# A change to a kernel

A Trainium2 kernel in raw Bass. Each change is traced through the code before it is run; then its result is given, and at the end why.

## The inputs

From the reference program:

~~~python
kernel_name = 'mk_flamingo_gated_d2_seqx_r4_9dbcd0'
~~~

The reference program's inputs, by name, type and shape:

~~~text
x: float32 [8, 512, 256]
ctx_1024: float32 [8, 512, 256]
g_xattn: float32 [2]
g_ffn: float32 [2]
L0_xattn_gamma_media: float32 [256]
L0_xattn_beta_media: float32 [256]
L0_xattn_gamma_lat: float32 [256]
L0_xattn_beta_lat: float32 [256]
L0_xattn_Wq: float32 [256, 1024]
L0_xattn_bq: float32 [1024]
L0_xattn_Wkv: float32 [256, 2048]
L0_xattn_bkv: float32 [2048]
L0_xattn_Wo: float32 [1024, 256]
L0_xattn_bo: float32 [256]
L0_ffn_Wg: float32 [256, 16]
L0_ffn_w1: float32 [16, 256, 1024]
L0_ffn_w2: float32 [16, 1024, 256]
L1_xattn_w_q: float32 [256, 256]
L1_xattn_w_k: float32 [256, 256]
L1_xattn_w_v: float32 [256, 256]
L1_xattn_w_o: float32 [256, 256]
L1_ffn_gate_w: float32 [8, 256]
L1_ffn_gate_bias: float32 [8]
L1_ffn_w1: float32 [8, 512, 256]
L1_ffn_w2: float32 [8, 256, 512]
L1_ffn_w3: float32 [8, 512, 256]
L1_ffn_sw1: float32 [512, 256]
L1_ffn_sw2: float32 [256, 512]
L1_ffn_sw3: float32 [512, 256]
~~~

## The kernel

This version passes the check below. Parts that the changes do not touch are left out, as marked.

~~~python
from contextlib import ExitStack
import numpy as np
import concourse.bass as bass
from concourse import mybir
ALU = mybir.AluOpType
ACT = mybir.ActivationFunctionType
AX = mybir.AxisListType
F32 = mybir.dt.float32
F32R = mybir.dt.float32r
I32 = mybir.dt.int32
P = 128
B, S, D = 8, 512, 256
TB = S // P
NT = B * TB
DC = D // P
BANK = 512
EPS = 1e-5
H0, DH0 = 8, 128
INNER = H0 * DH0
# ... lines 20 to 25 left out
def known(v, value):
    return isinstance(v, int) and v == value
def flat(ap):
    n = len(ap.shape) - 1
    names = "abcd"[:n]
    return ap.rearrange(f"p {' '.join(names)} -> p ({' '.join(names)})") if n > 1 else ap
# ... lines 32 to 37 stand in the diff
        def sb(name, shape, dt=F32):
            return ctx.enter_context(nc.sbuf_tensor("a_" + name, shape, dt))
        def sem(name):
            return ctx.enter_context(nc.semaphore("a_" + name))
# ... lines 42 to 44 left out
        wo = [sb("wo_hi", [P, H0, D], F32R), sb("wo_lo", [P, H0, D], F32R)]
        affine = sb("affine", [P, 4, D])
        bias = sb("bias", [P, H0, 3])
# ... lines 48 to 65 left out
        row_sum = sb("row_sum", [P, 2, TB])
        inv_sum = sb("inv_sum", [P, 2, TB])
        prob = sb("prob", [P, TB, KV0])
        turned = sb("turned", [P, KV0])
# ... lines 70 to 78 stand in the diff
        cleared = sem("cleared")
        w_load = [sem("w_load_A"), sem("w_load_B")]
        w_split = sem("w_split")
        big_hi = sem("big_hi")
# ... lines 83 to 89 left out
        pj_full = sem("pj_full")
        pj_out = sem("pj_out")
        hi_done = sem("hi_done")
        s_full = sem("s_full")
# ... lines 94 to 106 stand in the diff
        acc_init = sem("acc_init")
        stored = sem("stored")
        (x_d, ctx_d, g_x, g_f, gm, bm, gl, bl, wq_d, bq_d, wkv_d, bkv_d, wo_d, bo_d) = t_in
        xv = x_d.rearrange("b (t p) d -> p b t d", p=P)
        cv = ctx_d.rearrange("b (t p) d -> p b t d", p=P)
        x1v = x1_dram.rearrange("b (t p) d -> p b t d", p=P)
        wq_v = wq_d.rearrange("(c p) (h d) -> p h c d", p=P, d=DH0)
        wk_v = wkv_d[:, 0:INNER].rearrange("(c p) (h d) -> p h c d", p=P, d=DH0)
# ... lines 115 to 120 stand in the diff
        def by_query(side, qt):
            return side[:, :, qt * P:(qt + 1) * P].rearrange("p k (a j) -> p k a j", a=4)
        def from_blocks(view):
            return view.rearrange("p (a k j) -> p k a j", a=4, k=KT0)
        def at(v4, i):
            return v4[:, bass.ds(i, 1)].rearrange("p o t d -> p (o t) d")
        FIRST = (("pro", 2), ("pro", 3), ("qk", 0), ("pro", 0), ("pro", 1), ("qk", 1), ("qk", 2))
        def plan(b, hp, par):
            n = 8 * b + 2 * hp + par
            if par == 0:
                steps = "scores0 turn3 qk0 qk1 scores1 tr0 fin0 tr1 scores2 fin1 hi0 scores3 qk2 v0 v1 hi1 v2 out0 turn2 v3 out1"
            elif hp == 1 and b:
                steps = "scores0 turn3 qk0 zt0 scores1 tr0 fin0 tr1 scores2 fin1 hi0 zt1 scores3 lg0 qk1 qk2 out0 turn2 hi1 out1"
            elif hp == 2 and b:
                steps = "scores0 turn3 qk0 scores1 tr0 fin0 tr1 scores2 fin1 hi0 cn0 scores3 qk1 qk2 out0 turn2 hi1 out1"
            elif hp < 3:
                steps = "scores0 turn3 qk0 scores1 tr0 fin0 tr1 scores2 fin1 hi0 scores3 qk1 qk2 out0 turn2 hi1 out1"
            elif b < B - 1:
# ... lines 139 to 159 stand in the diff
            if n:
                FIN_DONE[n - 1] = START[n] + uses.index(("fin", 1)) + 1
# ... lines 162 to 168 stand in the diff
            return kT[part][:, par, (j - 1) * S:j * S]
        block = ctx.enter_context(nc.Block())
        def batches(eng, pair):
            for b in range(B):
# ... lines 173 to 175 left out
        def _(sp):
            dma = nc.sync.dma_start
            def load_x(b):
                dma(x_in[:, TB:, :], at(xv, b)).then_inc(x_load, 16)
            def load_ctx(b):
                dma(x_in[:, 0:TB, :], at(cv, b)).then_inc(x_load if b else media_affine, 16)
            def load_w(n, h, par):
                dma(w_stage[:, par, 0], at(wq_v, h)).then_inc(w_load[par], 16)
                dma(w_stage[:, par, 1], at(wk_v, h)).then_inc(w_load[par], 16)
# ... lines 185 to 220 left out
            def regroup(n, t):
                sp.wait_ge(block_turned, 2 * n + t + 1)
                dma(blocks_dram[t], turned[:] if t == 0 else prob[:, 0, :]).then_inc(turned_out, 16)
# ... lines 224 to 227 left out
            def step(b, hp, par):
                n, h = 8 * b + 2 * hp + par, (2 * hp + par + 4) % H0
# ... lines 230 to 236 left out
                if (hp, par) == (0, 1):
                    if b:
                        sp.wait_ge(pj_out, OUT_DONE[8 * b - 1])
                        dma(at(x1v, b - 1), x_acc[:, (b - 1) % 2]).then_inc(stored, 16)
# ... lines 241 to 251 left out
        def _(pool):
            g = nc.gpsimd
            K.fill(nc, pool)
            for i, value in enumerate((-0.5, EPS, DH0 ** -0.5, 0.0)):
# ... lines 256 to 262 left out
            def split_w(n, par, after):
                done = 4 + 2 * n + 5 * (1 + min((n + 2) // 8, B - 1))
                pool.wait_ge(w_load[par], after)
                if not (isinstance(n, int) and n < 2):
# ... lines 267 to 317 left out
            def low(n, t):
                pool.wait_ge(turned_hi, 2 * n + t + 1)
                g.tensor_tensor(by_query(pT[1], t), from_blocks(staged[t]), by_query(pT[0], t).bitcast(F32), ALU.subtract).then_inc(turned_lo, 1)
# ... lines 321 to 344 left out
        def _(act):
# ... lines 346 to 355 left out
            def use_bank(use, u, bank, n, par, b):
                kind, j = use
                src = pj[:, bank, :]
                if not highs(use):
                    return
                if use == ("qk", 0) and n < 0:
                    act.wait_ge(set_up, 2)
                act.wait_ge(pj_full, u + 1)
                if kind == "qk":
                    i = min(j, 1)
# ... lines 366 to 394 stand in the diff
                    a(flat(wv[0][:]), wv_in, ACT.Copy).then_inc(big_hi, 1)
            def step(b, hp, par):
                n = 8 * b + 2 * hp + par
                u = START[n]
                late = None
                steps = [at for at in plan(b, hp, par) if at[0] != "tr"]
                for (kind, j), following in zip(steps, steps[1:] + [None]):
                    if kind == "scores" and following[0] not in ("fin", "scores"):
                        late = j
# ... lines 404 to 431 stand in the diff
            def lo(out, ps, hi_ap, bias_ap=None):
                if bias_ap is None:
                    return ve.tensor_tensor(out, ps, hi_ap.bitcast(F32), ALU.subtract)
                return ve.scalar_tensor_tensor(out, ps, bias_ap, hi_ap.bitcast(F32), ALU.add, ALU.subtract)
            def use_bank(use, u, k, bank, n, par, b):
                kind, j = use
                src = pj[:, bank, :]
                if highs(use):
                    dve.wait_ge(hi_done, k + 1)
                else:
                    dve.wait_ge(pj_full, u + 1)
                if kind == "qk":
                    i = min(j, 1)
# ... lines 445 to 450 stand in the diff
                    lo(kvT[1][:, c, span], src, kvT[0][:, c, span]).then_inc(pj_out, 1)
                elif kind == "out":
                    if j == 0:
                        dve.wait_ge(pj_out, u)
                        dve.wait_ge(acc_init, (n - 1) // 8 + 1)
                        dve.wait_ge(inv_done, n)
                    for t in range(2):
                        tile = x_acc[:, (n - 1) // 8 % 2, 2 * j + t]
                        last = ve.scalar_tensor_tensor(tile, src[:, t * D:(t + 1) * D], inv_sum[:, 1 - par, 2 * j + t:2 * j + t + 1], tile, ALU.mult, ALU.add)
                    last.then_inc(pj_out, 1)
                elif kind == "tb":
                    dve.wait_ge(loaded, 16 * N_CONST)
                    ve.tensor_tensor(tbo[:], tbo[:], src[:, 0:D], ALU.add).then_inc(pj_out, 1)
                    dve.wait_ge(pj_out, u + 1)
                    dve.wait_ge(big_hi, 1)
                    ve.tensor_scalar(tbo[:], tbo[:], tg[:, 0:1], None, ALU.mult).then_inc(set_up, 1)
                elif kind == "zt":
                    if n // 8 == 1 and j == 0:
                        dve.wait_ge(cleared, N_CLEARED)
                    ve.tensor_copy(zT[:, j], src).then_inc(pj_out, 1)
                elif kind == "lg":
                    ve.tensor_copy(flat(route.logits[:]), src[:, 0:TB * E0]).then_inc(pj_out, 1)
                elif kind == "cn":
# ... lines 474 to 485 stand in the diff
                    dve.wait_ge(turned_lo, 2 * n - 1)
                elif t == 1:
                    dve.wait_ge(block_turned, 2 * n + 1)
                out = turned[:] if t == 0 else prob[:, 0, :]
                ve.transpose(out.rearrange("p (c k j) -> p k c j", c=4, k=KT0),
                             prob[:, t, :].rearrange("p (k c j) -> p k c j", k=KT0, c=4)).then_inc(block_turned, 1)
# ... lines 492 to 494 left out
            def invert_sums(n, par):
                dve.wait_ge(exp_done, 4 * n + 4)
# ... lines 497 to 507 left out
            def statistics(b, part):
                T = 2 * TB
                if part == 0:
                    dve.wait_ge(x_load, 32 * b + 16)
                for t in ((0, 1, 2), (3, 4, 5), (6, 7))[part]:
# ... lines 513 to 517 left out
                if part < 2:
# ... lines 519 to 550 left out
            first_statistics(0)
            rescale(0, (4, 5, 6, 7))
            dve.wait_ge(aggr_done, 2 * TB)
            centre((0, 1, 2, 3))
# ... lines 555 to 565 stand in the diff
                if n:
                    invert_sums(n - 1, 1 - par)
                ahead = b < B - 1
                late = None
                for kind, j in plan(b, hp, par):
                    if kind == "hi":
                        continue
                    if kind == "pro" and j == 2:
                        late = (kind, j)
                        continue
# ... lines 576 to 590 stand in the diff
                        if at == (0, 0) and b or at == (0, 1) and not b:
                            init_acc(b)
                        elif at == (0, 1) and b:
                            route_measure(route, dve, b - 1)
                        elif at == (1, 0) and ahead:
                            statistics(b + 1, 0)
                        elif at == (1, 1) and ahead:
                            statistics(b + 1, 2)
                        elif at == (2, 0) and b:
                            dve.wait_ge(pj_out, ROUTED[("lg", 0), b - 1])
                            route_relate(route, dve, b - 1)
                        elif at == (3, 0) and b:
                            dve.wait_ge(pj_out, ROUTED[("cn", 0), b - 1])
                            route_add_up(route, dve, b - 1)
                    elif after == ("scores", 2):
                        if at == (0, 1) and not b:
                            dve.wait_ge(big_hi, 3)
                            ve.scalar_tensor_tensor(flat(wo[1][:]), wo_in, tg[:, 0:1], flat(wo[0][:]).bitcast(F32), ALU.mult, ALU.subtract).then_inc(wo_lo_done, 1)
                        elif at == (0, 1):
                            route_normalise(route, dve, b - 1)
                        elif at == (1, 0) and ahead:
                            statistics(b + 1, 1)
                        elif at == (2, 0) and b:
                            route_number(route, dve, b - 1)
                            route_choose(route, dve, b - 1)
                        elif at == (3, 0) and b:
                            route_number_rows(route, dve, b - 1)
                    elif after == ("scores", 3):
                        if at == (3, 1) and b:
                            route_locate(route, dve, b - 1)
                            route_keep(route, dve, b - 1)
            def pair(b, hp):
                step(b, hp, 0)
                step(b, hp, 1)
# ... lines 625 to 643 stand in the diff
                    last = mm3(t, pj[:, bank, :], v[0][:, kt, d], v[1][:, kt, d], pT[0][:, kt, :], pT[1][:, kt, :], kt == 0, kt == KT0 - 1)
                return last
# ... lines 646 to 651 stand in the diff
                    pe.wait_ge(wv_lo_done, 1)
                elif kind == "tb":
                    pe.wait_ge(loaded, 16 * N_CONST)
                    pe.wait_ge(wo_load, 16)
                elif kind == "out" and j == 0:
                    pe.wait_ge(wo_lo_done, 1)
                    pe.wait_ge(pj_out, FIN_DONE[n - 1])
                elif kind == "lg":
# ... lines 660 to 665 stand in the diff
                    span = (slice(S, KV0), slice(0, S), slice(S, KV0))[j]
                    for c in range(DC):
                        last = mm3(t, dst, wqk[0][:, 1 - par, min(j, 1), c], wqk[1][:, 1 - par, min(j, 1), c],
                                   kvT[0][:, c, span], kvT[1][:, c, span], c == 0, c == DC - 1)
                elif kind == "v":
                    for kt in (2 * j, 2 * j + 1):
                        for c in range(DC):
                            two = slice(hp * 256, hp * 256 + 256) if isinstance(hp, int) else bass.ds(hp * 256, 256)
                            last = mm3(t, dst[:, (kt % 2) * 256:(kt % 2) * 256 + 256],
                                       kvT[0][:, c, kt * P:(kt + 1) * P], kvT[1][:, c, kt * P:(kt + 1) * P],
                                       wv[0][:, c, two], wv[1][:, c, two], c == 0, c == DC - 1)
                elif kind == "pro":
# ... lines 678 to 683 stand in the diff
                        last = mm3(t, dst[:, (tt % 2) * D:(tt % 2) * D + D], oT[0][:, q], oT[1][:, q],
                                   wo[0][:, (n - 1) % H0], wo[1][:, (n - 1) % H0], True, True)
                elif kind == "tb":
                    for h in range(H0):
                        last = t.matmul(dst[:, 0:D], bias[:, h, 2:3].to_broadcast([P, P]), wo_in.rearrange("p (h n) -> p h n", n=D)[:, h],
                                        start=h == 0, stop=h == H0 - 1)
                elif kind == "zt":
                    last = route_turn(route, pe, dst, j, n // 8 - 1)
                elif kind == "lg":
                    last = route_score(route, dst, zT)
                elif kind == "cn":
                    last = route_count(route, pe, dst, n // 8 - 1)
                else:
                    last = finish(n - 1, 1 - par, bank, j)
                if is_use(use):
                    last.then_inc(pj_full, 1)
            def scores(n, qt, par):
                if not (isinstance(n, int) and 4 * n + qt < 2):
                    pe.wait_ge(exp_done, 4 * n + qt - 1)
                for half in range(2):
                    span = slice(half * S, (half + 1) * S)
# ... lines 705 to 727 stand in the diff
                pe.wait_ge(pj_out, KEYS_DONE[n])
                for kind, j in plan(b, hp, par):
                    if kind in ("tr", "hi"):
# ... lines 731 to 751 stand in the diff
CT0 = C0 // P
FAR = 1 << 20
def each_batch(eng, batch):
    batch(0)
# ... lines 756 to 759 left out
def pick_cols(table, b, n):
    return table[:, n * b:n * b + n] if isinstance(b, int) else table[:, bass.ds(n * b, n)]
# ... lines 762 to 765 left out
def normalise_and_score(nc, name, x_dram, wg_d, E, K, mv, z, x, ffn, logits):
    with ExitStack() as ctx:
        def sb(n, shape, dt=F32):
            return ctx.enter_context(nc.sbuf_tensor(name + n, shape, dt))
        def sem(n):
            return ctx.enter_context(nc.semaphore(name + n))
# ... lines 772 to 774 left out
        ps_t = ctx.enter_context(nc.psum_tensor(name + "T", [P, 2, DC, BANK], F32))
        ps_l = ctx.enter_context(nc.psum_tensor(name + "logit", [E, 2, BANK], F32))
        ps_b = ctx.enter_context(nc.psum_tensor(name + "back", [P, 2, BANK], F32))
# ... lines 778 to 780 left out
        z_ready, t_full, t_out = sem("z_ready"), sem("t_full"), sem("t_out")
# ... lines 782 to 808 left out
        def _(act):
            def batch(b, i, par):
                if b >= 2:
                    act.wait_ge(l_full, b - 1)
                for c in range(DC):
                    act.wait_ge(t_full, DC * b + c + 1)
                    nc.scalar.activation(yT[:, par, c, :], ps_t[:, par, c, :], ACT.Copy).then_inc(t_out, 1)
                if b:
                    keep_turned(b - 1, 1 - par)
            def keep_turned(b, par):
# ... lines 819 to 821 left out
                nc.scalar.activation(lT[:, par, :], ps_l[:, par, :], ACT.Copy).then_inc(l_out, 1)
# ... lines 823 to 825 left out
        def _(pe):
            t_ = nc.tensor
            def score(b, par):
                pe.wait_ge(t_out, DC * b + DC)
# ... lines 830 to 834 left out
            def turn_logits(b, par):
# ... lines 836 to 838 left out
                for t in range(TB):
                    last = t_.transpose(ps_b[:, par, t * E:(t + 1) * E], lT[:, par, t * P:(t + 1) * P], K.ident[0:E, 0:E])
                last.then_inc(b_full, 1)
            def batch(b, i, par):
                pe.wait_ge(z_ready, TB * b + TB)
                if b >= 2:
                    pe.wait_ge(t_out, DC * (b - 1))
                for c in range(DC):
                    for t in range(TB):
                        last = t_.transpose(ps_t[:, par, c, t * P:(t + 1) * P], z[:, TB * b + t, c * P:(c + 1) * P], K.ident[:])
                    last.then_inc(t_full, 1)
# ... lines 850 to 912 left out
class Route:
    def __init__(self, nc, ctx, K, tg, z, x_acc, wg_d, rows_d, route_row, route_w):
        def sb(name, shape, dt=F32):
            return ctx.enter_context(nc.sbuf_tensor("r_" + name, shape, dt))
        def sem(name):
            return ctx.enter_context(nc.semaphore("r_" + name))
# ... lines 919 to 928 left out
        self.step, self.rstd_ready, self.exp_done, self.scattered = sem("step"), sem("rstd_ready"), sem("exp_done"), sem("scattered")
# ... lines 930 to 992 left out
def route_keep(r, dve, b):
# ... lines 994 to 998 left out
    dve.wait_ge(r.exp_done, b + 1)
# ... lines 1000 to 1008 left out
def route_scatter(r, pool, b):
    pool.wait_ge(r.step, route_done(r, "row_i", b))
    for t in range(TB):
        at = bass.IndirectOffsetOnAxis(ap=r.row_i[:, TB * b + t:TB * b + t + 1], axis=0)
        r.nc.gpsimd.indirect_dma_start(r.rows_d, at, r.z[:, t, :], None, bounds_check=E0 * C0 - 1, oob_is_err=False).then_inc(r.scattered, 16)
def route_exponentials(r, act, b):
    act.wait_ge(r.step, route_done(r, "rel", b))
    r.nc.scalar.activation(flat(r.ex[:]), flat(r.rel[:]), ACT.Exp).then_inc(r.exp_done, 1)
# ... lines 1017 to 1019 left out
        last = r.nc.tensor.transpose(dst[:, t * P:(t + 1) * P], r.z[:, t, c * P:(c + 1) * P], r.K.ident[:])
# ... lines 1021 to 1032 left out
def layer0_experts(nc, route, x1_dram, d_in, w1_d, w2_d, d_out, K):
    with ExitStack() as ctx:
        def sb(name, shape, dt=F32):
            return ctx.enter_context(nc.sbuf_tensor("e_" + name, shape, dt))
        def sem(name):
            return ctx.enter_context(nc.semaphore("e_" + name))
        def psum(name, banks):
            return ctx.enter_context(nc.psum_tensor("e_" + name, [P, banks, BANK], F32))
        HB = FT0 // 2
# ... lines 1042 to 1048 left out
        ps_h, ps_t, ps_o = psum("h", HB), psum("t", 1), psum("o", 1)
        w1_load, w2_load, row_load, stored = ([sem(f"{n}{p}") for p in range(2)] for n in ("w1_load", "w2_load", "row_load", "stored"))
        w1_hi, w1_lo, w2_hi, w2_lo = sem("w1_hi"), sem("w1_lo"), sem("w2_hi"), sem("w2_lo")
        t_full, t_hi, t_out = sem("t_full"), sem("t_hi"), sem("t_out")
# ... lines 1053 to 1058 left out
        def steps(eng, step):
# ... lines 1060 to 1071 left out
        def _(sp):
# ... lines 1073 to 1078 left out
            def step(e, i, par):
                if not early(e, 2):
                    sp.wait_ge(t_full, e - 1)
# ... lines 1082 to 1114 left out
        def _(act):
            a = nc.scalar.activation
            def split_w1(e, i, par):
# ... lines 1118 to 1120 left out
                a(flat(w1[0][:, par]), flat(w1_in[:, par]), ACT.Copy).then_inc(w1_hi, 1)
            def split_w2(e, i, par):
# ... lines 1123 to 1125 left out
                a(flat(w2[0][:, par]), flat(w2_in[:, par]), ACT.Copy).then_inc(w2_hi, 1)
            def rows_hi(e, par):
                act.wait_ge(t_full, e + 1)
                a(flat(rT[0][:, par]), ps_t[:, 0, :], ACT.Copy).then_inc(t_hi, 1)
# ... lines 1130 to 1148 left out
        def _(dve):
            ve = nc.vector
            def rows_lo(e, par):
                dve.wait_ge(t_hi, e + 1)
                ve.tensor_tensor(flat(rT[1][:, par]), ps_t[:, 0, :], flat(rT[0][:, par]).bitcast(F32), ALU.subtract).then_inc(t_out, 1)
# ... lines 1154 to 1161 left out
            def step(e, i, par):
                for j in range(HB):
                    dve.wait_ge(h_hi, HB * e + j + 1)
                    part = slice(2 * j, 2 * j + 2)
# ... lines 1166 to 1196 left out
        def _(pe):
            t_ = nc.tensor
            def turn_rows(e, i, par):
                pe.wait_ge(row_load[par], 16 * i + 16)
                if not known(e, 0):
                    pe.wait_ge(t_out, e)
# ... lines 1203 to 1205 left out
                last.then_inc(t_full, 1)
            def first_product(e, par):
                pe.wait_ge(t_out, e + 1)
# ... lines 1209 to 1249 left out
def layer1_attention(nc, x1_dram, ctx_d, wqT_d, wkT_d, wvT_d, woT_d, route_row, route_w, d_out, tg, x3_dram, result_mv, qk_dram, K):
    with ExitStack() as ctx:
        def sb(name, shape, dt=F32):
            return ctx.enter_context(nc.sbuf_tensor("c_" + name, shape, dt))
        def sem(name):
            return ctx.enter_context(nc.semaphore("c_" + name))
        prob = sb("prob", [P, KT1, 2, S])
# ... lines 1257 to 1276 left out
        pT = [sb("pT_hi", [P, KT1 - 1, 2, S], F32R), sb("pT_lo", [P, KT1 - 1, 2, S], F32R)]
# ... lines 1278 to 1296 left out
        s_full, exp_done = sem("s_full"), sem("exp_done")
# ... lines 1298 to 1315 left out
        def side(name):
            return ps_x[:, TURN[name] % 2, :]
        STAGED = {name: j for j, name in enumerate(name for name in names if name[0] in "qk")}
# ... lines 1319 to 1333 left out
        def _(sp):
# ... lines 1335 to 1339 left out
            def keep(kind, c, b):
# ... lines 1341 to 1345 left out
                side = STAGED[kind, c, b] % 2
                for odd in range(2):
                    half = stage[64 * odd:64 * odd + 64, side].bitcast(F32)
                    dma(rows[odd][:, 0:4:3] if kind == "k" else rows[odd][:, 0:2], half).then_inc(staged[side], 16)
                    dma(rows[odd][:, 1] if kind == "k" else rows[odd][:, 3], half[:, 0]).then_inc(staged[side], 16)
# ... lines 1351 to 1359 left out
            def set_max(g):
                sp.wait_ge(x_out, TURN["max", g % 4, g // 4] + 1)
                pairs = slice(2 * (g % 4), 2 * (g % 4) + 2)
                for odd in range(2):
                    for part in range(2):
                        at = 64 * odd + 32 + part
                        dma(q_rows[at:at + 1, pairs].bitcast(F32), max_rows[part][2 * odd:2 * odd + 2, g % 2].bitcast(F32)).then_inc(max_set[g % 2], 16)
# ... lines 1367 to 1423 left out
        def _(pool):
# ... lines 1425 to 1447 left out
            def prob_low(n, kt):
                pool.wait_ge(hi_act, 3 * n + kt)
                g.tensor_tensor(flat(pT[1][:, kt - 1]), flat(prob[:, kt]), flat(pT[0][:, kt - 1]).bitcast(F32), ALU.subtract).then_inc(lo_pool, 1)
# ... lines 1451 to 1478 left out
        def _(act):
            a = nc.scalar.activation
            def side_high(name, dst):
                act.wait_ge(x_full, TURN[name] + 1)
                a(dst, side(name), ACT.Copy).then_inc(x_hi, 1)
# ... lines 1484 to 1491 left out
            def value_high(i, b):
# ... lines 1493 to 1495 left out
                src = side(("v", i, b))
                a(v_place(b, 2 * i, 0), per_head(src, 0), ACT.Copy)
                a(v_place(b, 2 * i + 1, 0), per_head(src, 1), ACT.Copy).then_inc(x_hi, 1)
            def back_high(c, b):
                side_high(("back", c, b), oT[0][:, c])
            def max_high(g):
# ... lines 1502 to 1505 left out
                a(max_rows[0][:, g % 2], side(name)[0:4], ACT.Copy).then_inc(x_hi, 1)
# ... lines 1507 to 1510 left out
            def exp(n, kt):
                act.wait_ge(s_full, KT1 * n + kt + 1)
                if n and kt:
                    act.wait_ge(lo_pool, 3 * n - 3 + kt)
                elif n:
                    act.wait_ge(first_done, n)
                a(flat(prob[:, kt]), flat(ps_s[:]), ACT.Exp).then_inc(exp_done, 1)
            def prob_high(n, kt):
                if n:
                    act.wait_ge(values_done, 3 * n - 3 + kt)
                act.wait_ge(exp_done, KT1 * n + kt + 1)
                a(flat(pT[0][:, kt - 1]), flat(prob[:, kt]), ACT.Copy).then_inc(hi_act, 1)
            def copy_sums(f):
                act.wait_ge(values_done, 3 * f + 3)
                if f >= 2:
                    act.wait_ge(x_full, TURN["fin", (f - 2) % PAIRS, (f - 2) // PAIRS] + 1)
                a(o_raw[:, f % 2], ps_v[0:VW, f % 2, :], ACT.Copy).then_inc(o_copied, 1)
            act.wait_ge(w_load, 64)
            for kind in range(2):
                for odd in range(2):
                    a(by_column(w_qk[0], kind, odd), by_row(kind, odd), ACT.Copy, scale=DH1 ** -0.5 if kind else 1.0).then_inc(w_hi, 1)
# ... lines 1532 to 1540 left out
            a(flat(w_v[0][:]), flat(w_in[:, 2]), ACT.Copy).then_inc(w_hi, 1)
            a(flat(w_o[0][:]), flat(wo_in), ACT.Copy).then_inc(w_hi, 1)
# ... lines 1543 to 1594 left out
        def _(dve):
            ve = nc.vector
            def lo(out, value, hi):
                return ve.tensor_tensor(out, value, hi.bitcast(F32), ALU.subtract)
            def turn_low(kind, c, b):
# ... lines 1600 to 1602 left out
                lo(both[1][:, c], side(name), both[0][:, c]).then_inc(x_out, 1)
            def project_low(kind, c, b):
# ... lines 1605 to 1607 left out
                lo(both[:, 1], side(name), both[:, 0]).then_inc(x_out, 1)
            def value_low(i, b):
                dve.wait_ge(x_hi, HIGH["v", i, b] + 1)
                src = side(("v", i, b))
                lo(v_place(b, 2 * i, 1), per_head(src, 0), v_place(b, 2 * i, 0))
                lo(v_place(b, 2 * i + 1, 1), per_head(src, 1), v_place(b, 2 * i + 1, 0)).then_inc(x_out, 1)
            def back_low(c, b):
                name = ("back", c, b)
                dve.wait_ge(x_hi, HIGH[name] + 1)
                lo(oT[1][:, c], side(name), oT[0][:, c]).then_inc(x_out, 1)
# ... lines 1618 to 1624 left out
            def max_low(g):
                name = ("max", g % 4, g // 4)
                dve.wait_ge(x_hi, HIGH[name] + 1)
                lo(max_rows[1][:, g % 2], side(name)[0:4], max_rows[0][:, g % 2]).then_inc(x_out, 1)
            def finish(i, b):
                f = 8 * b + i
                name = ("fin", i, b)
                src = turned(side(name))
                dve.wait_ge(x_full, TURN[name] + 1)
                ve.reciprocal(o_inv[:, i % 2], src[:, :, 64:66]).then_inc(fin_step, 1)
# ... lines 1635 to 1640 left out
            def project_out(i, b):
                name = ("out", i, b)
                dve.wait_ge(x_full, TURN[name] + 1)
                part = flat(x[:, b % 4, 2 * i:2 * i + 2])
# ... lines 1645 to 1760 left out
        def _(pe):
# ... lines 1762 to 1766 left out
            def turn(kind, c, b):
                src = c_in if kind == "ctx" else y
                if kind == "ctx":
                    pe.wait_ge(c_load, 16 * b + 16)
                else:
                    pe.wait_ge(y_ready, TB * b + TB)
                dst = side_bank((kind, c, b))
                for t in range(TB):
                    last = t_.transpose(dst[:, t * P:(t + 1) * P], src[:, t, c * P:(c + 1) * P], K.ident[:])
                last.then_inc(x_full, 1)
            def project(kind, c, b, some=range(DC)):
# ... lines 1778 to 1781 left out
                dst = side((kind, c, b))
# ... lines 1783 to 1787 left out
            def project_values(i, b, some=range(2)):
# ... lines 1789 to 1791 left out
                dst = side(("v", i, b))
# ... lines 1793 to 1799 left out
            def turn_maxima(g):
                pe.wait_ge(max_done, 8 * g + 8)
                dst = side_bank(("max", g % 4, g // 4))
# ... lines 1803 to 1805 left out
            def turn_sums(i, b):
                pe.wait_ge(o_copied, 8 * b + i + 1)
                dst = turned(side_bank(("fin", i, b)))
# ... lines 1809 to 1811 left out
            def turn_back(c, b):
                pe.wait_ge(x_out, TURN["fin", 4 * c + 3, b] + 1)
                dst = side_bank(("back", c, b))
# ... lines 1815 to 1817 left out
            def project_out(i, b, some=range(2)):
# ... lines 1819 to 1821 left out
                dst = side(("out", i, b))
# ... lines 1823 to 1956 left out
NR = (TOP * B * S + E1 * (R1 - 1)) // R1
# ... lines 1958 to 1960 left out
def layer1_gate(nc, x3_dram, result_mv, wg_d, bias_d, K, tg, z, acc, ffn, rows, weight, tile_expert):
    with ExitStack() as ctx:
        def sb(name, shape, dt=F32):
            return ctx.enter_context(nc.sbuf_tensor("g_" + name, shape, dt))
        def sem(name):
            return ctx.enter_context(nc.semaphore("g_" + name))
# ... lines 1967 to 1983 left out
        loaded, rel_ready, exp_done, chosen_ready, counted, step = (
# ... lines 1985 to 2048 left out
class SharedWeights:
    def __init__(self, nc, ctx, shared):
        def sem(name):
            return ctx.enter_context(nc.semaphore("m_" + name))
# ... lines 2053 to 2057 left out
def layer1_experts(nc, K, w1_d, w3_d, w2_d, ffn, z, acc, rows, weight, tile_expert, tg, rows_in, out_dram):
    with ExitStack() as ctx:
        def sb(name, shape, dt=F32):
            return ctx.enter_context(nc.sbuf_tensor("m_" + name, shape, dt))
        def sem(name):
            return ctx.enter_context(nc.semaphore("m_" + name))
        NS = B * S // R1
        NA = NS - 2
        HALF = NT // 2
        SIDES = 6
# ... lines 2068 to 2076 left out
        ps_h = ctx.enter_context(nc.psum_tensor("m_h", [P, FT1, 2, R1], F32))
        ps_o = ctx.enter_context(nc.psum_tensor("m_o", [P, 2, RT, D], F32))
        ps_t = ctx.enter_context(nc.psum_tensor("m_t", [P, 2, DC, R1], F32))
# ... lines 2080 to 2083 left out
        t_full, t_hi, t_out = (sem(n) for n in ("t_full", "t_hi", "t_out"))
# ... lines 2085 to 2087 left out
        FIRST = NA + NR
# ... lines 2089 to 2164 left out
        def _(pool):
# ... lines 2166 to 2171 left out
            def add(n):
# ... lines 2173 to 2177 left out
                for t in range(RT):
                    at = row_in[:, (n - NA) % SIDES, t, D:D + 1].bitcast(I32)
# ... lines 2180 to 2255 left out
        def _(dve):
            ve = nc.vector
            def lo(out, value, hi):
                return ve.tensor_tensor(out, value, hi.bitcast(F32), ALU.subtract)
# ... lines 2260 to 2290 left out
            for n in range(LAST + 1):
# ... lines 2292 to 2307 left out
                if n in (4, 6):
                    half = n // 6
                    part = slice(HALF * half, HALF * half + HALF)
# ... lines 2311 to 2316 left out
        def _(pe):
# ... lines 2318 to 2344 left out
            def turn_rows(n):
                if routed(n):
                    src = row_in[:, (n - NA) % SIDES]
                    pe.wait_ge(row_load[n % 2], 16 * ((n - NA) // 2) + 16)
                else:
                    src = z[:, tokens(n)]
# ... lines 2351 to 2369 left out
class Constants:
    def __init__(self, nc, ctx):
        def sb(name, shape, dt=F32):
            return ctx.enter_context(nc.sbuf_tensor("k_" + name, shape, dt))
        self.ident = sb("ident", [P, P])
        self.ident_r = sb("ident_r", [P, P], F32R)
        self.ones = sb("ones", [P, P])
        self.before = sb("before", [P, P])
# ... lines 2378 to 2383 left out
        step, g = self.filled, nc.gpsimd
# ... lines 2385 to 2397 left out
def flamingo(nc, t_in, out):
    with ExitStack() as ctx:
# ... lines 2400 to 2406 left out
        qk = dram("qk_dram", (2, 2, DC, P, 4, S))
# ... lines 2408 to 2446 left out
~~~

## The check

Each version is built for the chip and then run in the instruction-level simulator with its race detector on. The run must end, and the outputs must be finite and agree with the reference within bounds. A version can fail by a data race, a semaphore race, a deadlock, NaN or inf, wrong values, a read of memory that it has not written, or a refusal by the build. The simulator fills memory that was never written with NaN and refuses most reads of bytes that still belong to an earlier tile. The race detector takes semaphore waits and drains, with what follows from them, as order. Queue order serves between TensorE's matmuls and transposes, except in the row-tile case below; on another engine it does not order a compute instruction's write after an earlier compute instruction's read, whatever the distance. It also counts as data races, when nothing orders them, two engines on one PSUM bank and 32-partition quadrant, reads included; two matmuls from different row tiles of one tiling mode into one bank and quadrant; and two Pool instructions in which different Q7 cores both read or both write the same 16 partitions, the cores being counted from each operand's start partition. A wait on an engine's compute instruction covers its earlier compute instructions. Most reads of SBUF or PSUM bytes last written under another tensor's name are refused, padding included.

## Change 1, to the kernel above

~~~diff
--- before.py
+++ after.py
@@ -32,6 +32,7 @@
 def pick(ap, i):
     one = ap[:, i:i + 1] if isinstance(i, int) else ap[:, bass.ds(i, 1)]
     return one.rearrange("p o n -> p (o n)")
+RING = 4
 def layer0_attention(nc, t_in, K, tg, route, x1_dram, tables, qk_dram, blocks_dram):
     ident = K.ident
     with ExitStack() as ctx:
@@ -70,9 +71,8 @@
         staged = [turned[:], prob[:, 1, :]]
         pT = [sb("pT_hi", [P, KT0, S], F32R), sb("pT_lo", [P, KT0, S], F32R)]
         oT = [sb("oT_hi", [P, S], F32R), sb("oT_lo", [P, S], F32R)]
-        pj = ctx.enter_context(nc.psum_tensor("a_pj", [P, 2, BANK], F32))
+        pj = ctx.enter_context(nc.psum_tensor("a_pj", [P, RING, BANK], F32))
         ps_s = ctx.enter_context(nc.psum_tensor("a_scores", [P, 2, KV0], F32))
-        ps_t = ctx.enter_context(nc.psum_tensor("a_probT", [P, 2, BANK], F32))
         loaded = sem("loaded")
         lat_affine, media_affine, bias_load, wv_load, wo_load = (
             sem(name) for name in ("lat_affine", "media_affine", "bias_load", "wv_load", "wo_load"))
@@ -94,13 +94,10 @@
         max_done = sem("max_done")
         exp_done = sem("exp_done")
         inv_done = sem("inv_done")
-        t_full = sem("t_full")
         block_turned = sem("block_turned")
         turned_out = sem("turned_out")
         turned_back = [sem("turned_back_0"), sem("turned_back_1")]
         turned_hi, turned_lo = sem("turned_hi"), sem("turned_lo")
-        t_hi = sem("t_hi")
-        t_out = sem("t_out")
         scaled = sem("scaled")
         bn_done = sem("bn_done")
         aggr_done = sem("aggr_done")
@@ -115,6 +112,7 @@
         wv_v = wkv_d[:, INNER:].rearrange("(c p) n -> p c n", p=P)
         wo_v = wo_d.rearrange("(h p) n -> p h n", p=DH0)
         N_CONST = 3
+        TURNS = ("left", "right")
         wv_in, wo_in = x_acc[:].rearrange("p a t d -> p (a t d)"), flat(y[:])
         ZEROS = tables[0].shape[0] * D // (P * 1024)
         N_CLEARED = 16 * sum(1 for n in range(8) if (n + 1) * ZEROS // 8 > n * ZEROS // 8) + 16 * 8 * 3
@@ -139,21 +137,29 @@
                 steps = "scores0 turn3 pro2 scores1 pro3 scores2 pro0 tr0 fin0 tr1 scores3 fin1 qk0 pro1 hi0 qk2 out0 qk1 turn2 hi1 out1"
             else:
                 steps = "scores0 turn3 scores1 tr0 fin0 tr1 scores2 fin1 hi0 scores3 out0 turn2 hi1 out1"
+            for qt in "23":
+                steps = steps.replace("turn" + qt, "left" + qt + " right" + qt)
             steps = [(step[:-1], int(step[-1])) for step in steps.split()]
             if n == 0:
-                steps = [step for step in steps if step[0] not in ("fin", "out") and step != ("turn", 3)]
+                steps = [step for step in steps if step[0] not in ("fin", "out") and step not in (("left", 3), ("right", 3))]
                 steps.insert(steps.index(("qk", 2)) + 1, ("tb", 0))
             return steps
         def is_use(step):
-            return step[0] in ("qk", "v", "out", "pro", "zt", "lg", "cn", "tb") or step == ("fin", 1)
+            return step[0] in TURNS + ("qk", "v", "out", "pro", "zt", "lg", "cn", "tb") or step == ("fin", 1)
         def highs(step):
-            return step[0] in ("qk", "v", "pro") or step == ("fin", 1)
-        START, HIGH_START, FIN_DONE, OUT_DONE, KEYS_DONE = [7], [7], {}, {}, {0: 7}
+            return step[0] in TURNS + ("qk", "v", "pro") or step == ("fin", 1)
+        START, HIGH_START, FIN_DONE, OUT_DONE, KEYS_DONE, TURNED, LAID = [7], [7], {}, {}, {0: 7}, {}, {}
         ROUTED = {}
         for n in range(B * H0):
             uses = [step for step in plan(n // 8, n % 8 // 2, n % 2) if is_use(step)]
             if ("qk", 2) in uses:
                 KEYS_DONE[n + 1] = START[n] + max(uses.index(("qk", 1)), uses.index(("qk", 2))) + 1
+            for j in range(1, 4, 2):
+                if ("pro", j) in uses:
+                    LAID[n, j // 2] = START[n] + uses.index(("pro", j)) + 1
+            for qt in range(2, TB):
+                if ("right", qt) in uses:
+                    TURNED[n - (qt == 3), qt] = START[n] + uses.index(("right", qt)) + 1
             for use in (("zt", 1), ("lg", 0), ("cn", 0)):
                 if use in uses:
                     ROUTED[use, n // 8 - 1] = START[n] + uses.index(use) + 1
@@ -162,7 +168,7 @@
                 OUT_DONE[n - 1] = START[n] + uses.index(("out", 1)) + 1
             START.append(START[n] + len(uses))
             HIGH_START.append(HIGH_START[n] + sum(highs(use) for use in uses))
-        FIN_DONE[B * H0 - 1], OUT_DONE[B * H0 - 1] = START[-1] + 1, START[-1] + 3
+        TURNED[B * H0 - 1, 3], FIN_DONE[B * H0 - 1], OUT_DONE[B * H0 - 1] = START[-1] + 2, START[-1] + 3, START[-1] + 5
         def qk_dst(part, j, par):
             if j == 0:
                 return qT[part][:, par]
@@ -366,29 +372,27 @@
                     a(qk_dst(0, j, 1 - par), src, ACT.Identity, bias=bias[:, (n + 1) % H0, i:i + 1]).then_inc(hi_done, 1)
                 elif kind == "v":
                     a(flat(v[0][:, 2 * j:2 * j + 2, :]), src, ACT.Copy).then_inc(hi_done, 1)
+                elif kind in TURNS:
+                    half = TURNS.index(kind)
+                    a(pT[0][:, 4 * half:4 * half + 4, j * P:(j + 1) * P], src.rearrange("p (k q) -> p k q", k=4), ACT.Copy).then_inc(hi_done, 1)
                 elif kind == "pro":
                     c, half = j % 2, j // 2
                     a(kvT[0][:, c, half * S:(half + 1) * S], src, ACT.Copy).then_inc(hi_done, 1)
                 else:
                     a(oT[0][:], src, ACT.Copy).then_inc(hi_done, 1)
-            def prob_high(n, qt):
-                for half in range(2):
-                    act.wait_ge(t_full, 4 * n + 2 * qt - 4 + half + 1)
-                    a(pT[0][:, 4 * half:4 * half + 4, qt * P:(qt + 1) * P],
-                      ps_t[:, half, :].rearrange("p (k q) -> p k q", k=4), ACT.Copy).then_inc(t_hi, 1)
             def staged_high(n, t):
                 act.wait_ge(turned_back[t], 64 * n + 64)
                 a(by_query(pT[0], t), from_blocks(staged[t]), ACT.Copy).then_inc(turned_hi, 1)
             def exp(n, qt, par):
                 act.wait_ge(max_done, 4 * n + qt + 1)
                 if n and qt >= 2:
-                    act.wait_ge(t_full, 4 * n + 2 * qt - 6)
+                    act.wait_ge(pj_full, TURNED[n - 1, qt])
                 elif n and qt == 1:
                     act.wait_ge(turned_lo, 2 * n)
                 a(prob[:, qt, :], ps_s[:, qt % 2, :], ACT.Exp, bias=neg_max[:, qt:qt + 1],
                   accum_out=row_sum[:, par, qt:qt + 1]).then_inc(exp_done, 1)
             for u, use in enumerate(FIRST):
-                use_bank(use, u, u % 2, -1, 1, 0)
+                use_bank(use, u, u % RING, -1, 1, 0)
                 if use == ("pro", 1):
                     dma(wo_in.rearrange("p (h n) -> p h n", n=D), wo_v).then_inc(wo_load, 16)
                     act.wait_ge(wv_load, 48)
@@ -404,28 +408,26 @@
                         continue
                     if kind == "scores":
                         exp(n, j, par)
-                    elif kind == "turn":
-                        prob_high(n - (j == 3), j)
                     elif kind == "hi":
                         staged_high(n, j)
                     elif is_use((kind, j)):
-                        use_bank((kind, j), u, u % 2, n, par, b + 1)
+                        use_bank((kind, j), u, u % RING, n, par, b + 1)
                         u += 1
-                    if late is not None:
+                    if late is not None and kind != "left":
                         exp(n, late, par)
                         late = None
                     if n == 1 and (kind, j) == ("scores", 1):
                         act.wait_ge(big_hi, 1)
                         act.wait_ge(wo_load, 16)
                         a(flat(wo[0][:]), wo_in, ACT.Identity, scale=tg[:, 0:1]).then_inc(big_hi, 1)
-                    if b and (hp, par) == (2, 0) and (kind, j) == ("turn", 2):
+                    if b and (hp, par) == (2, 0) and (kind, j) == ("right", 2):
                         route_exponentials(route, act, b - 1)
             def pair(b, hp):
                 step(b, hp, 0)
                 step(b, hp, 1)
             batches(act, pair)
-            prob_high(8 * B - 1, 3)
-            use_bank(("fin", 1), START[8 * B], START[8 * B] % 2, 8 * B, 0, 0)
+            for i, use in enumerate((("left", 3), ("right", 3), ("fin", 1))):
+                use_bank(use, START[8 * B] + i, (START[8 * B] + i) % RING, 8 * B, 0, 0)
         @block.vector
         def _(dve):
             ve = nc.vector
@@ -445,6 +447,10 @@
                     lo(qk_dst(1, j, 1 - par), src, qk_dst(0, j, 1 - par), bias[:, (n + 1) % H0, i:i + 1]).then_inc(pj_out, 1)
                 elif kind == "v":
                     lo(flat(v[1][:, 2 * j:2 * j + 2, :]), src, flat(v[0][:, 2 * j:2 * j + 2, :])).then_inc(pj_out, 1)
+                elif kind in TURNS:
+                    half = TURNS.index(kind)
+                    side = [pT[i][:, 4 * half:4 * half + 4, j * P:(j + 1) * P] for i in range(2)]
+                    lo(side[1], src.rearrange("p (k q) -> p k q", k=4), side[0]).then_inc(pj_out, 1)
                 elif kind == "pro":
                     c, half = j % 2, j // 2
                     span = slice(half * S, (half + 1) * S)
@@ -474,12 +480,6 @@
                     ve.tensor_copy(flat(route.counts[:]), src[:, 0:2 * TB * E0]).then_inc(pj_out, 1)
                 else:
                     lo(oT[1][:], src, oT[0][:]).then_inc(pj_out, 1)
-            def prob_low(n, qt):
-                for half in range(2):
-                    dve.wait_ge(t_hi, 4 * n + 2 * qt - 4 + half + 1)
-                    dst = pT[1][:, 4 * half:4 * half + 4, qt * P:(qt + 1) * P]
-                    src = pT[0][:, 4 * half:4 * half + 4, qt * P:(qt + 1) * P]
-                    lo(dst, ps_t[:, half, :].rearrange("p (k q) -> p k q", k=4), src).then_inc(t_out, 1)
             def turn_blocks(n, t):
                 dve.wait_ge(exp_done, 4 * n + t + 1)
                 if t == 0 and n:
@@ -555,11 +555,11 @@
             dve.wait_ge(bias_load, 32)
             ve.tensor_scalar(bias[:, :, 0:1], bias[:, :, 0:1], DH0 ** -0.5, None, ALU.mult).then_inc(set_up, 1)
             for u in range(2):
-                use_bank(FIRST[u], u, u, u % 2, -1, 1, 0)
+                use_bank(FIRST[u], u, u, u % RING, -1, 1, 0)
             dve.wait_ge(set_up, 2)
             rescale(0, (0, 1, 2, 3))
             for u in range(2, 7):
-                use_bank(FIRST[u], u, u, u % 2, -1, 1, 0)
+                use_bank(FIRST[u], u, u, u % RING, -1, 1, 0)
             def step(b, hp, par):
                 n = 8 * b + 2 * hp + par
                 u, k = START[n], HIGH_START[n]
@@ -576,15 +576,13 @@
                     if kind == "scores":
                         row_max(n, j)
                         if late:
-                            use_bank(late, u, k, u % 2, n, par, b + 1)
+                            use_bank(late, u, k, u % RING, n, par, b + 1)
                             u, k = u + 1, k + highs(late)
                             late = None
-                    elif kind == "turn":
-                        prob_low(n - (j == 3), j)
                     elif kind == "tr":
                         turn_blocks(n, j)
                     elif is_use((kind, j)):
-                        use_bank((kind, j), u, k, u % 2, n, par, b + 1)
+                        use_bank((kind, j), u, k, u % RING, n, par, b + 1)
                         u, k = u + 1, k + highs((kind, j))
                     at, after = (hp, par), (kind, j)
                     if after == ("tr", 0):
@@ -625,19 +623,17 @@
             batches(dve, pair)
             n, u = 8 * B, START[8 * B]
             invert_sums(n - 1, 1)
-            prob_low(n - 1, 3)
-            use_bank(("fin", 1), u, HIGH_START[n], u % 2, n, 0, 0)
-            for j in range(2):
-                use_bank(("out", j), u + 1 + j, 0, (u + 1 + j) % 2, n, 0, 0)
+            for i, use in enumerate((("left", 3), ("right", 3), ("fin", 1), ("out", 0), ("out", 1))):
+                use_bank(use, u + i, HIGH_START[n] + i, (u + i) % RING, n, 0, 0)
         @block.tensor
         def _(pe):
             t = nc.tensor
             def free_bank(u):
-                if not (isinstance(u, int) and u < 2):
-                    pe.wait_ge(pj_out, u - 1)
+                if u >= RING:
+                    pe.wait_ge(pj_out, u - RING + 1)
             def finish(n, par, bank, part):
                 if part == 0:
-                    pe.wait_ge(t_out, 4 * n + 4)
+                    pe.wait_ge(pj_out, TURNED[n, 3])
                     pe.wait_ge(turned_lo, 2 * n + 2)
                 for kt in range(4 * part, 4 * part + 4):
                     d = slice(par * DH0, (par + 1) * DH0)
@@ -646,6 +642,8 @@
             def use_bank(use, u, bank, n, par, b, hp):
                 kind, j = use
                 dst = pj[:, bank, :]
+                if kind == "qk" and (n, int(j != 1)) in LAID:
+                    pe.wait_ge(pj_out, LAID[n, int(j != 1)])
                 if kind == "qk" and j == 0:
                     pe.wait_ge(w_split, n + 2)
                 elif kind == "v" and j == 0:
@@ -660,6 +658,8 @@
                     pe.wait_ge(pj_out, ROUTED[("zt", 1), n // 8 - 1])
                 elif kind == "pro" and j in (2, 0):
                     pe.wait_ge(y_ready, 8 * b + (4 if j == 2 else 8))
+                elif kind == "left":
+                    pe.wait_ge(exp_done, 4 * (n - (j == 3)) + j + 1)
                 if use != ("fin", 1):
                     free_bank(u)
                 if kind == "qk":
@@ -678,6 +678,10 @@
                     c, half = j % 2, j // 2
                     for tt in range(TB):
                         last = t.transpose(dst[:, tt * P:(tt + 1) * P], y[:, half * TB + tt, c * P:(c + 1) * P], ident[:])
+                elif kind in TURNS:
+                    for k in range(4):
+                        kt = 4 * TURNS.index(kind) + k
+                        last = t.transpose(dst[:, k * P:(k + 1) * P], prob[:, j, kt * P:(kt + 1) * P], ident[:])
                 elif kind == "out":
                     for tt in (2 * j, 2 * j + 1):
                         q = slice(tt * P, (tt + 1) * P)
@@ -705,23 +709,13 @@
                     q = slice(qt * P, (qt + 1) * P)
                     last = mm3(t, ps_s[:, qt % 2, span], qT[0][:, par, q], qT[1][:, par, q], kT[0][:, par, span], kT[1][:, par, span], True, True)
                 last.then_inc(s_full, 1)
-            def turn(n, qt):
-                pe.wait_ge(exp_done, 4 * n + qt + 1)
-                for half in range(2):
-                    m = 4 * n + 2 * qt - 4 + half
-                    if not (isinstance(m, int) and m < 2):
-                        pe.wait_ge(t_out, m - 1)
-                    for k in range(4):
-                        kt = 4 * half + k
-                        last = t.transpose(ps_t[:, half, k * P:(k + 1) * P], prob[:, qt, kt * P:(kt + 1) * P], ident[:])
-                    last.then_inc(t_full, 1)
             pe.wait_ge(K.filled, 9)
             for u, use in enumerate(FIRST):
                 if use == ("qk", 0):
                     pe.wait_ge(pj_out, 2)
                 elif use == ("qk", 1):
                     pe.wait_ge(pj_out, 5)
-                use_bank(use, u, u % 2, -1, 1, 0, 0)
+                use_bank(use, u, u % RING, -1, 1, 0, 0)
             def step(b, hp, par):
                 n = 8 * b + 2 * hp + par
                 u = START[n]
@@ -731,21 +725,17 @@
                         continue
                     if kind == "scores":
                         scores(n, j, par)
-                    elif kind == "turn":
-                        turn(n - (j == 3), j)
                     else:
-                        use_bank((kind, j), u, u % 2, n, par, b + 1, hp)
+                        use_bank((kind, j), u, u % RING, n, par, b + 1, hp)
                         u += is_use((kind, j))
             def pair(b, hp):
                 step(b, hp, 0)
                 step(b, hp, 1)
             batches(pe, pair)
             n, u = 8 * B, START[8 * B]
-            turn(n - 1, 3)
-            for part in range(2):
-                use_bank(("fin", part), u, u % 2, n, 0, B, 4)
-            for j in range(2):
-                use_bank(("out", j), u + 1 + j, (u + 1 + j) % 2, n, 0, B, 4)
+            for i, use in enumerate((("left", 3), ("right", 3), ("fin", 0), ("fin", 1), ("out", 0), ("out", 1))):
+                at = u + i - (i > 2)
+                use_bank(use, at, at % RING, n, 0, B, 4)
 E0, F0 = 16, 1024
 C0 = (B * S + E0 - 1) // E0
 FT0 = F0 // P
~~~

### Trace

Step 1. Hunks in order.
- `RING = 4` is added at module level.
- `pj` grows from 2 to 4 banks; `ps_t` (2 banks) goes.
- Semaphores `t_full`, `t_hi`, `t_out` go; `TURNS` is added.
- `plan` turns `turnN` into `leftN rightN`. `is_use` and `highs` include both. Tables `TURNED` and `LAID` are added, and the tail values change.
- ACT: `prob_high` becomes a branch of `use_bank`, `exp` waits on `pj_full`, a late exp is held past `left`, and banks go by `u % RING`.
- DVE: `prob_low` becomes a branch of `use_bank`, with a new tail.
- PE: `free_bank` distance is 4; `finish` waits on `TURNED`, `qk` on `LAID`, `left` on `exp_done`. `turn` becomes a branch, with a new tail.

Step 2. PSUM space. `KV0` is 1024 (two halves of S), so `ps_s` takes 4 banks and `pj` 4: 8 in all, as with 2 + 4 + 2 before. This fills the 16 KiB exactly, and each `pj[:, bank, :]` is one 2 KiB bank.

Step 3. Do the engines agree on u? For n = 0 the plan drops fin, out, left3 and right3, then adds tb: uses are qk0, qk1, qk2, tb0, v0, v1, v2, left2, right2, v3, so START[1] = 17. ACT raises u for every `is_use`, DVE likewise, and PE by `u += is_use(...)`; fin0 raises none. HIGH_START[1] = 7 + 9 = 16, and ACT increments `hi_done` once per high use, tb excepted. DVE delays only pro2, and the next step in its list is scores1, which performs it before pro3. The order of u is kept.

Step 4. Bank reuse. PE waits `pj_wait` in the form `pe.wait_ge(pj_out, u - RING + 1)`. At u = 4 this is 1, so use 0 is evacuated; at u = 17 it is 14, so use 13 is out. DVE waits `hi_done` before reading, so its `pj_out` also covers ACT's read of that bank. The two readers of one bank are thus ordered, as is the next writer. (Correction of wording: the semaphore is `pj_out`.)

Step 5. fin0 and fin1 share one accumulation group. PE between them issues only scores, into `ps_s`, and `tr` is skipped. No other use takes bank u % 4 between the parts, and no other first matmul clears its bits.

Step 6. `TURNED`. In step n, right3 belongs to n-1 and is stored under `[n - 1, 3]`; right2 is stored under `[n, 2]`. `finish(n - 1)` waits for `TURNED[n-1, 3]`, the count after DVE has written pT low for column block 3. Block 2 has a smaller u and is covered; blocks 0 and 1 are covered by `turned_lo`. v of the pair also comes earlier in u, so the looser ring loses nothing there.

Step 7. Does `prob` get overwritten too early? `exp(n, 2)` waits `pj_full >= TURNED[n-1, 2]`. `pj_full` equals u+1 on completion of right2, which is that value. For qt = 3 the key is `[n-1, 3]`, a use of step n issued before scores1. Both keys exist for n = 1: `TURNED[0, 2]` comes from step 0, `TURNED[0, 3]` from step 1. The reads in left precede right on PE, which finishes matmuls in order.

Step 8. Reads by left. `pe.wait_ge(exp_done, 4 * (n - (j == 3)) + j + 1)`: for left3 in step n it is 4n, exp(n-1, 3) being the 4n-th. For left2 it is 4n+3, exp(n, 2). Right follows on the same queue and needs no more.

Step 9. Writes of pT. left2 of n comes after fin1, which reads pT of n-1. ACT waits `pj_full` of left2, hence after fin1; DVE follows through `hi_done`. DVE's old read of pT[0] is ordered before ACT's rewrite: PE's finish waited for `pj_out`. Pool's `low` touches query blocks 0 and 1, DVE's branches 2 and 3.

Step 10. Which reads relied on ring distance 2? In the hp 3 plan the order is pro2, pro3, pro0, fin1, qk0, pro1, qk2, out0, qk1. With distance 2, qk1 came three after pro1 and was safe; distance 4 no longer gives this. `LAID[n, 0]` is pro1's count and `LAID[n, 1]` is pro3's. The test uses `int(j != 1)`: qk1 reads `slice(0, S)`, half 0; qk0 and qk2 read half 1. pro0 precedes pro1 and pro2 precedes pro3 in u. The match is exact. In the opening run, qk0 at u = 2 waits `pj_out` 2 and qk1 at u = 5 waits 5.

Step 11. Other consumers of DVE output. scores wait `KEYS_DONE[n]` at step start, the larger of qk1 and qk2, with qk0 before them. v in the following step is after that wait. out0 waits `FIN_DONE[n - 1]`, lg waits `ROUTED[("zt", 1), ...]`. qT, kT, v and oT high sides are rewritten by ACT only after a `pj_full` from PE, which had already waited for DVE's read of them. What zt and cn wait for lies in omitted lines and cannot be checked, nor can Pool's `split_w` wait.

Step 12. Deadlock? Middle step, n = 8, par 0. PE: scores0, left3 (needs exp(7, 3), issued in step 7), right3, qk0, qk1, scores1, fin0, scores2 (needs exp(8, 0)). ACT holds exp 0 across left3 and right3, then performs it: `kind != "left"` is false for left and true for right. DVE does row_max 0 first, then left3 and right3. Nothing in left3 or right3 needs exp(8, 0). In hp 3, scores3 waits for exp 1, which ACT does after pro3; PE issued pro3 before it, and DVE's pro2 waits only for scores1. left2 needs exp 2, done before ACT reaches left2. No cycle appears.

Step 13. Tail. PE: left3 at u, right3 u+1, fin0 u+2, fin1 (i = 3) u+2, out0 u+3, out1 u+4. ACT uses i = 0, 1, 2 for left, right, fin1; DVE runs i = 0..4, with k = HIGH_START + i for the three high ones. The table says `TURNED` +2, `FIN_DONE` +3, `OUT_DONE` +5, all agreeing. left3 with n = 64 waits `exp_done` 256, which is 4·64.

Step 14. Operand legality. Four fp32 transposes of 128 columns fill one bank, each start and row intact; ACT and DVE read PSUM with one PSUM input and write SBUF. Removed semaphores have no printed user left in this layer.

Step 15. Weighing. No fault was found. The riskiest access is qk1's read of kvT in the hp 3 step with the deeper ring, closed by `pe.wait_ge(pj_out, LAID[n, int(j != 1)])`. What remains is a hidden wait in the omitted route or Pool lines that leaned on the two-bank distance. The forecast is a pass.

Verdict before the run: it passes the check (chance of passing: 85 in 100).

### Result

The version passed the check. It also gave the right result on a Trainium2 chip.

## Why change 1 passed

A near version failed with a data race:

~~~text
RaceCondition: Single-core race (core 0)
READ(a_kvT_lo) without proper synchronization with prior op WRITE(a_kvT_lo) which is DVE instruction #214, but this READ is only synchronized with DVE instructions through #213.
Prior Instruction I-5031 : DVE TensorTensor wait:S[a_hi_done]>=80 out=[dt.float32r@a_kvT_lo_set+1536:[[2048, 128], [1, 512]]] in=[dt.float32@a_pj_set:[[2048, 128], [1, 512]], dt.float32@a_kvT_hi_set+1536:[[2048, 128], [1, 512]]] op=AluOpType.subtract  update:S[a_pj_out]++1
[cut]
~~~

From that version to this one:

~~~diff
--- before.py
+++ after.py
@@ -149,5 +149,5 @@
         def highs(step):
             return step[0] in TURNS + ("qk", "v", "pro") or step == ("fin", 1)
-        START, HIGH_START, FIN_DONE, OUT_DONE, KEYS_DONE, TURNED = [7], [7], {}, {}, {0: 7}, {}
+        START, HIGH_START, FIN_DONE, OUT_DONE, KEYS_DONE, TURNED, LAID = [7], [7], {}, {}, {0: 7}, {}, {}
         ROUTED = {}
         for n in range(B * H0):
@@ -155,4 +155,7 @@
             if ("qk", 2) in uses:
                 KEYS_DONE[n + 1] = START[n] + max(uses.index(("qk", 1)), uses.index(("qk", 2))) + 1
+            for j in range(1, 4, 2):
+                if ("pro", j) in uses:
+                    LAID[n, j // 2] = START[n] + uses.index(("pro", j)) + 1
             for qt in range(2, TB):
                 if ("right", qt) in uses:
@@ -640,4 +643,6 @@
                 kind, j = use
                 dst = pj[:, bank, :]
+                if kind == "qk" and (n, int(j != 1)) in LAID:
+                    pe.wait_ge(pj_out, LAID[n, int(j != 1)])
                 if kind == "qk" and j == 0:
                     pe.wait_ge(w_split, n + 2)
~~~

The deeper ring weakens `free_bank`. It used to wait for `pj_out` of `u - 1` and now waits for `u - RING + 1`. That wait had also ordered reads of `kvT` behind DVE's writes of its low half.

In the `pro` step n = 7, START[7] = 89:
- `pro3` is use 92, so its low half is laid at count 93.
- `qk0` is use 95. The ring alone gives 92, one short; two banks gave 94.
- `qk1`, use 99, gets 96, while `pro1` (use 96) needs 97.

The line that keeps both right is `pe.wait_ge(pj_out, LAID[n, int(j != 1)])`, with LAID[7, 1] = 93 and LAID[7, 0] = 97.

The near version lacks exactly that wait and table. Its message fits to the number. Offset 1536 is c = 1, half 1, so `pro3`. HIGH_START[7] = 76 puts `pro3` at k = 79, hence `a_hi_done` >= 80. "DVE instructions through #213" against #214 is the one missing count. The reader is not named; likely it is a matmul of `qk0`, the first to read that half.

The rule, shown by the message and matching the Trainium skill's big-picture page on independent engines, is that a PE read needs a wait covering the DVE write. PE's queue order cannot supply it.

The trace in hindsight. The forecast was right. Step 10 decided it: it asked which reads had leaned on ring distance 2 and matched each half to its `LAID` entry. It worked out the lost distance only for `qk1`; `qk0`, three uses after `pro3`, is short by the same one count and is likely the near version's failing read. Step 15 likewise names only `qk1` as riskiest, though the closing line covers both. Steps 11 and 15 left the waits for zt, cn, route and Pool's `split_w` open because those lines are left out; the pass settles them for the simulator, and the correct chip run shows no harm there.

To carry over. When a PSUM ring is deepened, list each matmul whose SBUF operand is written by the evacuation of an earlier use, and compare the count its bank wait still gives with the count that write needs; where it falls short, look for a wait of its own.
